# A change to a kernel

A Trainium2 kernel in raw Bass. Each change is traced through the code before it is run; then its result is given, and at the end why.

## The inputs

The reference program's inputs, by name, type and shape:

~~~text
x: float32 [4096, 128]
adj: float32 [4096, 4096]
L0_gnn_kernel: float32 [128, 128]
L0_gnn_bias: float32 [128]
L0_gnn_beta: float32 [4096]
L1_gnn_H_v: float32 [128, 1]
L2_gnn_W: float32 [128, 256]
L2_gnn_b: float32 [128]
L3_gnn_Wq: float32 [128, 128]
L3_gnn_bq: float32 [128]
L3_gnn_Wk: float32 [128, 128]
L3_gnn_bk: float32 [128]
L3_gnn_Wv: float32 [128, 128]
L3_gnn_bv: float32 [128]
L3_gnn_Ws: float32 [128, 128]
L3_gnn_bs: float32 [128]
L3_gnn_Wb: float32 [384, 1]
~~~

## The kernel

This version passes the check below. Parts that the changes do not touch are left out, as marked.

~~~python
from contextlib import ExitStack
import numpy as np
import concourse.bass as bass
from concourse import mybir
F32 = mybir.dt.float32
BF16 = mybir.dt.bfloat16
F16 = mybir.dt.float16
I32 = mybir.dt.int32
ALU = mybir.AluOpType
ACT = mybir.ActivationFunctionType
AX = mybir.AxisListType
P = 128
N = 4096
T = N // P
NB = 8
BW = N // NB
TB = BW // P
NQ = 4
MQ = T // NQ
SEEN = 2 * (NQ - 1)
H = 4
C = P // H
NC = N // P
QC = 4
QW = QC * P
# ... lines 26 to 32 stand in the diff
ZERO_ROW = NB * P * T * TB
FT = 8
GROUPS = T // FT
FIN_LINKS = 1 + 7 * GROUPS
EPS = 1e-5
NEG = -1e30
HIGH = 1e30
LOW = 0.1 * NEG
SCALE = float(np.float32(1.0) / np.float32(np.sqrt(C)))
def build(nc, x, adj_rows, k0, b0, beta, hv, w2, b2, wq, bq, wkvs, bkvs, wb, out, h1_table, h2_table, kv_table,
          adj_table, mask_table):
    ctx = ExitStack()
    with ctx:
        def sb(name, shape, dt=F32):
            return ctx.enter_context(nc.sbuf_tensor(name, shape, dt))
        def sem(name):
            return ctx.enter_context(nc.semaphore(name))
# ... lines 50 to 55 left out
        ident = sb("ident", [P, P])
# ... lines 57 to 77 left out
        work = sb("work", [P, 31240])
# ... lines 79 to 92 left out
        stage = sb("stage", [P, NBUF, QC], I32)
        node_flat = sb("node_flat", [P, FLAT * QC], I32)
# ... lines 95 to 105 left out
        step_at = sb("step_at", [P, STEPS])
        steps = sb("steps", [P, 1])
        stepsi = sb("stepsi", [P, 1], I32)
# ... lines 109 to 116 left out
        adj_flat = sb("adj_flat", [P, FLAT * QC], I32)
        pairs = sb("pairs", [P, 2 * NB + 1], I32)
        ring = work[:, 0:4 * 4096].rearrange("p (q m n) -> p q m n", q=NQ, m=MQ)
        selfterm = work[:, 16384:20480].rearrange("p (t f) -> p t f", t=T)
        degp = work[:, 20480:22528].rearrange("p (q n) -> p q n", q=NQ)
        half_sum = work[:, 16384:18432].rearrange("p (m n) -> p m n", m=MQ // 2)
        quarter_sum = work[:, 18432:19456].rearrange("p (m n) -> p m n", m=MQ // 4)
        hbeta = work[:, 19456:19968].rearrange("p (t f) -> p t f", t=TB)
        upd = work[:, 22528:23040].rearrange("p (t f) -> p t f", t=TB)
        inv = work[:, 23040:23044]
        ag = work[:, 30216:31240].rearrange("p (h c n) -> p h c n", h=4, c=HALF)
# ... lines 128 to 146 stand in the diff
        acc3 = work[:, 25344:29700].rearrange("p (t h c) -> p t h c", t=T + 1, h=H)
        fin = work[:, 8704:12800].rearrange("p (v t f) -> p v t f", v=4, t=FT)
        qT = work[:, 20480:24704]
# ... lines 150 to 157 stand in the diff
        flag_ready = sem("flag_ready")
        slot_seen = sem("slot_seen")
        place_done = sem("place_done")
        place_read = sem("place_read")
        coded_ready = sem("coded_ready")
        list_done = sem("list_done")
        list_out = sem("list_out")
        fold_done = sem("fold_done")
# ... lines 166 to 172 left out
        ag_all = sem("ag_all")
        padded = sem("padded")
        bounds_ready = sem("bounds_ready")
        staged = {k: sem(f"staged{k}") for k in range(4)}
        ag_full = [sem(f"ag_full{h}") for h in range(4)]
        ag_stored = [sem(f"ag_stored{h}") for h in range(4)]
        qv_ready = sem("qv_ready")
        qv_done = sem("qv_done")
# ... lines 181 to 188 stand in the diff
        mean_done = sem("mean_done")
        lgT_ready = sem("lgT_ready")
        lg_done = sem("lg_done")
        mx_ready = {k: sem(f"mx_ready{k}") for k in (1, 3)}
        e_ready = {k: sem(f"e_ready{k}") for k in (1, 3)}
        al_ready = {k: sem(f"al_ready{k}") for k in (1, 3)}
        eT_done = {k: sem(f"eT_done{k}") for k in (1, 3)}
        eT_out = {k: sem(f"eT_out{k}") for k in (1, 3)}
        eT_outd = sem("eT_outd")
# ... lines 198 to 200 left out
        cap_ready = sem("cap_ready")
        mk_ready = sem("mk_ready")
        mk_free = sem("mk_free")
        mk_stored = [sem(f"mk_stored{b}") for b in range(NBUF)]
# ... lines 205 to 209 left out
        oT_out = sem("oT_out")
        o_done = sem("o_done")
# ... lines 212 to 230 left out
        link_sum = sem("link_sum")
        slot_full = [sem(f"slot_full{q}") for q in range(NQ)]
        slot_used = [sem(f"slot_used{q}") for q in range(NQ)]
        slot_summed = [sem(f"slot_summed{q}") for q in range(NQ)]
        agg_done = sem("agg_done")
        agg_out = sem("agg_out")
        up_done = sem("up_done")
        up_used = sem("up_used")
# ... lines 239 to 245 stand in the diff
            primed += [mx_ready[k], e_ready[k], e_ready[k], al_ready[k], eT_done[k], eT_out[k]]
        link_ln = sem("link_ln")
        link_up = sem("link_up")
        link_m = sem("link_m")
        link_u = sem("link_u")
        NLD = 15
        def wait(eng, s, value):
            if isinstance(value, int) and value <= 0:
                return
            eng.wait_ge(s, value)
        def settle(eng):
            eng.nop(nofuse=True)
        def each_tile(eng, body, n=T):
            for b in range(TB):
                body(b, b)
            with eng.Fori(1, n // TB) as i:
                for b in range(TB):
                    body(TB * i + b, b)
        def overlapped(eng, head, tail, lead=1, n=T):
# ... lines 265 to 269 left out
            with eng.Fori(1, n // TB - 1) as i:
# ... lines 271 to 277 left out
        def rows_stored(eng, k, t, b):
            wait(eng, row_stored[b], 4 * T * (k - 1) + 4 * (t - b))
        def wide_row(v):
            return v.rearrange("p (a f) -> p a f", a=1).to_broadcast([P, FT, P])
        def turned_out(i):
            return 2 if i == 0 else 7 * i - 2
        def blended(i):
            return 11 + 7 * i if i < GROUPS - 1 else FIN_LINKS
        class Quad:
            def __init__(self, turn, b):
                self.turn, self.b, self.q = turn + b // NBUF, b % NBUF, NBUF * turn + b
# ... lines 289 to 304 stand in the diff
            def __init__(self, dve, s, per, turn=0):
                self.dve, self.s, self.per, self.base, self.n = dve, s, per, per * turn, 0
            def __call__(self, ins):
                self.n += 1
                assert self.n <= self.per
                ins.then_inc(self.s, 1)
                self.dve.wait_ge(self.s, self.base + self.n)
                settle(self.dve)
            def end(self):
                assert self.n == self.per, self.n
        @block.sync
        def _(sp):
# ... lines 317 to 357 left out
            def adj_read(eng, k, q):
                if k == 3:
                    eng.wait_ge(s_read, H * q + 1)
                else:
                    s, n = {1: (lgT_ready, 1), 2: (pv_done[2], 2)}[k]
                    eng.wait_ge(s, q + n)
            def load_adj(k):
                def load(g):
                    q, b = g.q, g.b
                    if k == 3:
                        t = quad_value(sp, quad_tile, q, T)
                        sp.dma_start(mk[:, b, :], mask_table[bass.ds(q * P, P), :]).then_inc(ac_full[k][b], 16)
                        sp.dma_start(qs[:, b, :], qT[:, bass.ds(t * P, P)]).then_inc(ac_full[k][b], 16)
                        return
                    sp.dma_start(ac[:, b, :, :], adj_table[bass.ds(q * P + P, P), :]
                                 .rearrange("p (c n) -> p c n", c=QC)).then_inc(ac_full[k][b], 16)
                def store_mask(g):
                    sp.wait_ge(mk_ready, g.q + 3)
                    settle(sp)
                    sp.dma_start(mask_table[bass.ds(g.q * P, P), :], mk[:, g.b, :]).then_inc(mk_stored[g.b], 16)
                def mask_stored(g):
                    sp.wait_ge(mk_stored[g.b], 16 * (g.turn + 1))
                    settle(sp)
                    sp.sem_inc(mk_free, 1)
                def step(g):
                    adj_read(sp, k, g.q)
                    load(g.ahead(NBUF - 1))
                    if k == 1:
                        store_mask(g)
                        mask_stored(g)
# ... lines 388 to 393 stand in the diff
                    for n in range(NBUF - 1):
                        sp.dma_start(mask_table[bass.ds((end.q + n) * P, P), :], mk[:, 0, :]).then_inc(mk_all, 16)
# ... lines 396 to 402 stand in the diff
            last = sp.value_load(pairs[0:1, 2 * NB:2 * NB + 1], min_val=1, max_val=QUADS // 2)
            for n in range(BEHIND):
                sp.dma_start(adj_table[bass.ds(last * (2 * P) + (n + 3) * P, P), :].rearrange("p (c n) -> p c n", c=QC),
                             zeros[:, :].rearrange("p (a n) -> p a n", a=1).to_broadcast([P, QC, P])).then_inc(pads, 16)
            store_rows(1)
            sp.wait_ge(tables_ready, 1)
            sp.wait_ge(pads, 16 * (5 + BEHIND))
# ... lines 410 to 417 left out
            for i in range(GROUPS):
                sp.wait_ge(link_e[3], blended(i))
                sp.dma_start(out[FT * P * i:FT * P * (i + 1), :].rearrange("(t p) f -> p t f", p=P),
                             x_sb[:, FT * i:FT * i + FT, :]).then_inc(fin_out, 16)
            sp.wait_ge(fin_out, 16 * GROUPS)
        @block.gpsimd
        def _(pool):
# ... lines 425 to 432 left out
            nc.gpsimd.iota(step_at[:, :], [[NBUF, STEPS]], 0, 0, True).then_inc(iotas, 1)
# ... lines 434 to 440 left out
            nc.gpsimd.memset(ident[:, :], 0.0).then_inc(cst, 1)
# ... lines 442 to 445 left out
            nc.gpsimd.affine_select(out=ident[:, :], in_=ident[:, :], compare_op=ALU.not_equal, fill=1.0,
# ... lines 447 to 461 left out
            def place_quad(i, n):
                nc.gpsimd.tensor_copy(stage[:, n, :], adj_flat[:, bass.ds(2 * QC * i + QC * n, QC)]).then_inc(staged[0], 1)
# ... lines 464 to 485 left out
            with pool.Fori(0, 2 * NB) as n:
                pool.wait_ge(list_read, 2 * n + 4)
                settle(pool)
                first = pool.value_load(pairs[0:1, bass.ds(n, 1)], min_val=0, max_val=QUADS // 2)
                end = pool.value_load(pairs[0:1, bass.ds(n + 1, 1)], min_val=1, max_val=QUADS // 2)
                with pool.Fori(first, end) as i:
                    gather_pair(i)
            last = pool.value_load(pairs[0:1, 2 * NB:2 * NB + 1], min_val=1, max_val=QUADS // 2)
            gather_pair(last)
            half_gathered(last + 1, 3)
            store_half(last, 3)
            for h in range(3):
                pool.wait_ge(ag_stored[h], 16 * last + 32)
                settle(pool)
            pool.wait_ge(ag_stored[3], 16 * last + 32)
            settle(pool)
            pool.sem_inc(ag_all, 1)
            def gather_nodes(k):
                rows, table = {1: (hg1, h1_table), 2: (hg2, h2_table), 3: (kvg, kv_table)}[k]
                def place_index(g):
                    nc.gpsimd.tensor_copy(stage[:, g.b, :], node_flat[:, bass.ds(QC * g.q, QC)]).then_inc(staged[k], 1)
                def gather(g):
                    q, b = g.q, g.b
                    pool.wait_ge(staged[k], q + 1)
                    settle(pool)
                    for c in range(QC):
                        nc.gpsimd.indirect_dma_start(
# ... lines 513 to 519 stand in the diff
                    settle(pool)
                    gather(g.ahead(NBUF - 1))
# ... lines 522 to 534 stand in the diff
            pool.wait_ge(pads, 16 * (5 + BEHIND))
            gather_nodes(1)
            gather_nodes(2)
            pool.wait_ge(link_e[2], T // FT)
            nc.gpsimd.memset(acc3, 0.0).then_inc(state_reset[3], 1)
            gather_nodes(3)
            pool.wait_ge(wb_ready, 1)
            pool.wait_ge(post_done[3], T)
            for i in range(GROUPS):
                rows = xr[:, FT * i:FT * i + FT, :]
                wait(pool, xz_ready, i - 1)
                nc.gpsimd.tensor_tensor(xw[:, i % 2, :, :], rows, wide_row(wb_bc[:, P:2 * P]), ALU.mult).then_inc(xw_ready, 1)
            for i in range(GROUPS):
                rows = slice(FT * i, FT * i + FT)
                nc.gpsimd.tensor_tensor(x_sb[:, rows, :], x_sb[:, rows, :], xr[:, rows, :], ALU.add).then_inc(xs_ready, 1)
            pool.wait_ge(xs_ready, GROUPS)
            for i in range(GROUPS):
                rows = slice(FT * i, FT * i + FT)
# ... lines 553 to 555 left out
        def _(act):
# ... lines 557 to 613 left out
            grown, nbest, alpha, part = (sm[:, 3 + NBUF * n:3 + NBUF * n + NBUF] for n in range(1, 5))
            def exps1(g):
# ... lines 616 to 619 left out
                nc.scalar.activation(alpha[:, b:b + 1], grown[:, b:b + 1], ACT.Exp).then_inc(al_ready[1], 1)
                nc.scalar.activation(e1[:, b % 2, :], ps[:, b % 2, :], ACT.Exp, bias=nbest[:, b:b + 1],
                                     accum_out=part[:, b:b + 1]).then_inc(e_ready[1], 1)
            def mask1(g):
                act.wait_ge(mk_free, g.q + 1)
                nc.scalar.activation(mk[:, g.b, :], ps[:, g.b % 2, :], ACT.Relu, bias=half_neg[:, 0:1],
                                     scale=-1.0).then_inc(mk_ready, 1)
            def turned1(g):
                act.wait_ge(eT_done[1], g.q + 2)
                act.wait_ge(pv_done[1], g.q + 2)
                nc.scalar.activation(eT[:, :, 0, :], ps[:, 3, :].rearrange("p (c n) -> p c n", c=QC),
                                     ACT.Copy).then_inc(eT_out[1], 1)
            def step1(g):
                turned1(g)
                exps1(g.ahead(1))
                mask1(g.ahead(1))
            use_exp()
            act.wait_ge(tables_ready, 1)
            exps1(Quad(0, 0))
            mask1(Quad(0, 0))
            each_quad(act, step1)
# ... lines 641 to 647 left out
            grown3, nbest3, alpha3, part3 = (sm[:, NBUF * H * (n + 1):NBUF * H * (n + 2)].rearrange("p (b h) -> p b h", b=NBUF)
# ... lines 649 to 660 left out
            def turned3(g, c):
                act.wait_ge(eT_done[3], QC * g.q + c + 2)
                act.wait_ge(pv_done[3], g.q + 2)
                nc.scalar.activation(eT[:, c, :, :], ps[:, 5, :].rearrange("p (h n) -> p h n", h=H),
                                     ACT.Copy).then_inc(eT_out[3], 1)
            def outputs3(g):
                act.wait_ge(pv_done[3], g.q + 3)
                act.wait_ge(o_done, g.q + 1)
                nc.scalar.activation(outT[:, :], ps[:, 7, 0:P], ACT.Copy).then_inc(oT_out, 1)
            def step3(g):
                turned3(g, 2)
                exps3(g.ahead(1), (1, 2, 3))
                rescale(g.ahead(1))
                outputs3(g)
                turned3(g.ahead(1), 0)
                keys(g.ahead(3))
                exps3(g.ahead(2), (0,))
            use_exp()
            keys(Quad(0, 0))
            keys(Quad(0, 1))
            exps3(Quad(0, 0), range(H))
            rescale(Quad(0, 0))
            turned3(Quad(0, 0), 0)
            keys(Quad(0, 2))
            exps3(Quad(0, 1), (0,))
            each_quad(act, step3)
            def row_sums(i):
                act.wait_ge(xw_ready, i + 1)
                for j in range(FT):
                    ins = nc.scalar.activation(xw[:, i % 2, j, :], xw[:, i % 2, j, :], ACT.Copy,
                                               accum_out=xz[:, FT * i + j:FT * i + j + 1])
                ins.then_inc(xz_ready, 1)
            def exps_of(i):
                zeds = zed3[:, FT * i:FT * i + FT]
# ... lines 695 to 702 left out
        def _(dve):
# ... lines 704 to 708 left out
            def moments(k, count):
                if count is not None:
# ... lines 711 to 716 left out
                link(nc.vector.tensor_tensor(d, d, d, ALU.mult))
                link(nc.vector.tensor_scalar(a, a, 1.0 / P, EPS, ALU.mult, ALU.add))
                link(nc.vector.scalar_tensor_tensor(v, d, 0.25, a, ALU.mult, ALU.add))
# ... lines 720 to 723 left out
                link(nc.vector.scalar_tensor_tensor(nmean[:, :], a, -0.5, rstd[:, :], ALU.mult, ALU.mult))
                link(nc.vector.tensor_copy(lnw[:, 1, :], rstd[:, :]))
                link.end()
                nc.vector.tensor_copy(lnw[:, 0, :], nmean[:, :]).then_inc(ln_ready, 1)
            def node_terms(k):
                def score(t, b):
                    dve.wait_ge(ht_ready[1], t + 1)
                    wait(dve, post_done[1], t)
                    nc.vector.tensor_tensor_reduce(out=junk, in0=h_t[:, b, 0:P], in1=hv_bc[:, :], scale=1.0,
                                                   scalar=0.0, op0=ALU.mult, op1=ALU.add,
                                                   accum_out=h_t[:, b, P:P + 1]).then_inc(post_done[1], 1)
                def products(t, b):
# ... lines 736 to 738 left out
                    if k == 2:
                        nc.vector.tensor_copy(kvrow[:, b, 0:P], ps[:, bank, P:2 * P])
                        ins = nc.vector.tensor_tensor(acc[:, t, :], ps[:, bank, 0:P], b2_bc[:, :], ALU.add)
# ... lines 742 to 752 left out
            def place(nb):
# ... lines 754 to 757 left out
                link(nc.vector.tensor_tensor_scan(flat(run), flat(gate), of_tile, 0.0, ALU.mult, ALU.add))
# ... lines 759 to 761 left out
                link(nc.vector.scalar_tensor_tensor(flat(pos), flat(flag), -2.0 * N, flat(pos), ALU.mult, ALU.add))
# ... lines 763 to 774 left out
                link(nc.vector.tensor_tensor_scan(ends4[:, :], ones[:, 0:TB], quads[:, :], last_end[:, 0:1],
                                                  ALU.mult, ALU.add))
                nc.vector.tensor_copy(ends[:, bass.ds(nb * TB + 1, TB)], ends4[:, :])
                link(nc.vector.tensor_copy(bounds[:, bass.ds(nb * TB + 1, TB)], ends4[:, :]))
                link(nc.vector.tensor_scalar(pairs[:, bass.ds(2 * nb + 1, 2)], bounds[:, bass.ds(nb * TB + 2, TB // 2, step=2)], 1,
                                             None, ALU.logical_shift_right))
                link.end()
            def code(nb, j):
# ... lines 783 to 790 left out
                nc.vector.tensor_tensor(coded[:, b, 0, :, :], coded[:, b, 1, :, :], iota_r[:, :]
                                        .rearrange("p (a m) -> p a m", a=1).to_broadcast([P, NC, T]), ALU.mult).then_inc(coded_ready, 1)
# ... lines 793 to 795 left out
            def lists(nb, j):
                n = nb * TB + j
                link = Link(dve, link_l, 1, n)
                begin = dve.value_load(bounds[0:1, bass.ds(n, 1)], min_val=0, max_val=QUADS - NP)
                place = bass.ds(QC * begin, NC)
# ... lines 801 to 804 left out
                nc.vector.scalar_tensor_tensor(idxf[:, 0, :], got, -0.5 * N, there, ALU.add, ALU.mult)
                link(nc.vector.scalar_tensor_tensor(idxf[:, 1, :], got, row0[:, bass.ds(n, 1)], there, ALU.add, ALU.mult))
                nc.vector.tensor_scalar(node_flat[:, place], idxf[:, 0, :], float(N), None, ALU.add)
                nc.vector.tensor_scalar(adj_flat[:, place], idxf[:, 1, :], float(TB), float(ZERO_ROW), ALU.mult,
                                        ALU.add).then_inc(list_read, 1)
                link.end()
            def number_quads():
# ... lines 812 to 817 left out
                link(nc.vector.tensor_tensor(qcmp[:, :, :], ends_in, qcmp[:, :, :], ALU.mult))
# ... lines 819 to 822 left out
                for n, (v, table) in enumerate(((tile, quad_tile), (first, quad_first))):
                    if n:
                        dve.wait_ge(qv_done, n)
                    for c in range(3):
                        ins = nc.vector.tensor_scalar(qdiag[:, c, :], ident[:, :], v[:, c:c + 1], None, ALU.mult)
# ... lines 828 to 830 left out
                link(nc.vector.tensor_scalar(cap[:, :], quad_first[:, :], LOW - HIGH, HIGH, ALU.mult, ALU.add))
                link(nc.vector.tensor_scalar(step_at[:, :], step_at[:, :], ends[:, T:T + 1], None, ALU.is_lt))
                link(nc.vector.tensor_reduce(steps[:, :], step_at[:, :], AX.X, ALU.add))
                link.end()
                nc.vector.tensor_copy(stepsi[:, :], steps[:, :]).then_inc(tables_ready, 1)
                dve.wait_ge(tables_ready, 1)
            def reduce_slot(nb, q):
# ... lines 838 to 847 left out
                link.end()
                nc.vector.tensor_tensor(degp[:, q, :], quarter_sum[:, 0, :], quarter_sum[:, 1, :],
                                        ALU.add).then_inc(slot_summed[q], 1)
            def update(nb):
# ... lines 852 to 858 left out
                for j in range(TB):
                    ins = nc.vector.scalar_tensor_tensor(upd[:, j, :], got[:, j, :], inv[:, j:j + 1],
                                                         x_sb[:, nb * TB + j, :], ALU.mult, ALU.add)
# ... lines 862 to 865 left out
                link.end()
                row_stats(1, nb)
            def block0(nb, last):
                for q in range(NQ):
                    reduce_slot(nb, q)
                    if last is not None:
                        if q == 0:
                            place(last)
                        else:
                            list_quarters(last, q - 1)
                        code(last, q)
                        if q > 1:
                            lists(last, q - 2)
# ... lines 879 to 882 left out
                if last is not None:
                    list_quarters(last, TB - 1)
                    lists(last, TB - 2)
                    lists(last, TB - 1)
# ... lines 887 to 896 left out
            link(nc.vector.tensor_tensor(halves, ident[:, 0:2 * NC], ident[:, 2 * NC:4 * NC], ALU.add))
            nc.vector.tensor_tensor(sel[:, :], halves[:, 0:NC], halves[:, NC:2 * NC], ALU.add)
            link(nc.vector.tensor_scalar(row0[:, :], row0[:, :], 0.5 * N * TB, 1.0 / TB, ALU.add, ALU.mult))
            link.end()
# ... lines 901 to 923 left out
            want = sm[:, 0:1]
            best, grown, nbest, alpha, part = (sm[:, 3 + NBUF * n:3 + NBUF * n + NBUF] for n in range(5))
            def logits(g):
                q, b = g.q, g.b
                adj_loaded(dve, 1, g)
                nodes_gathered(dve, 1, g)
                dve.wait_ge(lgT_ready, q + 1)
                wait(dve, lg_done, q)
                link = Link(dve, link_a, 1, q)
                link(nc.vector.tensor_scalar(neg, ac[:, b, :, :].rearrange("p c n -> p (c n)"), 0.0, NEG,
# ... lines 934 to 940 stand in the diff
                q, b = g.q, g.b
                old = best[:, (b - 1) % NBUF:(b - 1) % NBUF + 1]
                capped = cap[:, bass.ds(q, 1)]
                dve.wait_ge(lg_done, q + 2)
                link = Link(dve, link_m, 2, q)
                link(nc.vector.tensor_reduce(want, ps[:, b % 2, :], AX.X, ALU.max))
                link(nc.vector.scalar_tensor_tensor(best[:, b:b + 1], old, capped, want, ALU.min, ALU.max))
                link.end()
                nc.vector.scalar_tensor_tensor(grown[:, b:b + 1], old, capped, best[:, b:b + 1], ALU.min, ALU.subtract)
                nc.vector.tensor_scalar(nbest[:, b:b + 1], best[:, b:b + 1], -1.0, None, ALU.mult).then_inc(mx_ready[1], 1)
            def add_up(g):
                q, b = g.q, g.b
                t = quad_value(dve, quad_tile, q, T)
                total = totals[:, bass.ds(t, 1), :].rearrange("p t a -> p (t a)")
                dve.wait_ge(al_ready[1], q + 2)
                dve.wait_ge(e_ready[1], q + 3)
                settle(dve)
# ... lines 958 to 964 stand in the diff
            def finish1():
                link = Link(dve, link_e[1], 1 + GROUPS)
                def update(i):
                    for t in range(FT * i, FT * i + FT):
                        ins = nc.vector.scalar_tensor_tensor(x_sb[:, t, :], acc[:, t, :], rden[:, t, :], x_sb[:, t, :],
                                                             ALU.mult, ALU.add)
                    link(ins)
                link(nc.vector.reciprocal(rden[:, :, :], totals[:, 0:T, :]))
                for i in range(GROUPS):
                    update(i)
                    for t in range(FT * i, FT * i + FT):
                        ins = nc.vector.bn_stats(stats[:, t, :], x_sb[:, t, :])
# ... lines 977 to 984 stand in the diff
            dve.wait_ge(post_done[1], T + 1)
            nc.vector.memset(sm[:, 3:3 + NBUF], 0.0)
            nc.vector.memset(totals[:, :, :], 1.0)
            nc.vector.tensor_copy(acc, hmean.rearrange("p (a f) -> p a f", a=1)
                                  .to_broadcast([P, T + 1, P])).then_inc(state_reset[1], 1)
# ... lines 990 to 995 stand in the diff
            finish1()
            dve.wait_ge(stat_done2, 1)
            moments(2, None)
            node_terms(2)
            def step2(g):
                q, b = g.q, g.b
                t = quad_value(dve, quad_tile, q, T)
                dve.wait_ge(pv_done[2], q + 3)
                settle(dve)
                nc.vector.tensor_tensor(acc[:, t, :], acc[:, t, :], ps[:, b, 0:P], ALU.add).then_inc(pv_read[2], 1)
                dve.wait_ge(pv_read[2], q + 3)
                settle(dve)
            nc.vector.memset(acc[:, T:T + 1, :], 0.0).then_inc(state_reset[2], 1)
            dve.wait_ge(state_reset[2], 2)
            each_quad(dve, step2)
            with dve.Fori(0, T // FT) as i:
                link = Link(dve, link_e[2], 1, i)
                tiles = bass.ds(FT * i, FT)
                xs = x_sb[:, tiles, :]
                link(nc.vector.scalar_tensor_tensor(xs, acc[:, tiles, :], 0.0, xs, ALU.max, ALU.add))
                link.end()
                for j in range(FT):
                    ins = nc.vector.bn_stats(stats[:, FT * i + j, :], x_sb[:, FT * i + j, :])
                ins.then_inc(stat_done2, 1)
            dve.wait_ge(stat_done2, T // FT + 1)
            moments(3, None)
            node_terms(3)
            best3, grown3, nbest3, alpha3, part3, capped3 = (
                sm[:, NBUF * H * (n + 1):NBUF * H * (n + 2)].rearrange("p (b h) -> p b h", b=NBUF) for n in range(6))
            per_head = (lambda v, n: v.rearrange("p (h a) -> p h a", a=1).to_broadcast([P, H, n]))
            def scores(g):
# ... lines 1027 to 1033 stand in the diff
                    settle(dve)
                    nc.vector.tensor_tensor_reduce(out=e[:, b % 2, h, :], in0=ps[:, 1 + h, :], in1=mk[:, b, :], scale=1.0,
                                                   scalar=capped3[:, b, h:h + 1], op0=ALU.subtract, op1=ALU.max,
                                                   accum_out=best3[:, b, h:h + 1]).then_inc(s_read, 1)
            def maxima3(g):
                q, b = g.q, g.b
                dve.wait_ge(s_read, H * q + H + 1)
                settle(dve)
                nc.vector.tensor_tensor(grown3[:, b, :], capped3[:, b, :], best3[:, b, :], ALU.subtract)
                nc.vector.tensor_scalar(nbest3[:, b, :], best3[:, b, :], -SCALE, None, ALU.mult).then_inc(mx_ready[3], 1)
                nc.vector.tensor_scalar(capped3[:, (b + 1) % NBUF, :], best3[:, b, :], cap[:, bass.ds(q + 1, 1)], None,
                                        ALU.min).then_inc(cap_ready, 1)
            def turned3(g, c):
                dve.wait_ge(eT_done[3], QC * g.q + c + 2)
                dve.wait_ge(pv_done[3], g.q + 2)
                nc.vector.tensor_copy(eT[:, c, :, :], ps[:, 6, :].rearrange("p (h n) -> p h n", h=H)).then_inc(eT_outd, 1)
            def add_up3(g):
# ... lines 1051 to 1058 left out
                link(nc.vector.tensor_tensor(heads, heads, per_head(alpha3[:, b, :], C + 1), ALU.mult))
                link.end()
                nc.vector.tensor_tensor(total, total, part3[:, b, :], ALU.add)
                dve.wait_ge(o_done, q + 2)
# ... lines 1063 to 1067 left out
            def finish3():
# ... lines 1069 to 1071 left out
                def zeds(i):
                    return zed3[:, FT * i:FT * i + FT]
                def outputs(i):
                    tiles = slice(FT * i, FT * i + FT)
                    link(nc.vector.tensor_tensor(out_of(i).rearrange("p t (c h) -> p t h c", h=H),
                                                 acc3[:, tiles, :, 0:C],
                                                 rden3[:, tiles, :].rearrange("p t (h a) -> p t h a", a=1)
                                                 .to_broadcast([P, FT, H, C]), ALU.mult))
                    link(nc.vector.tensor_tensor(prodw, out_of(i), wide_row(wb_bc[:, 0:P]), ALU.mult))
                    link(nc.vector.tensor_reduce(zeds(i), prodw, AX.X, ALU.add))
                    dve.wait_ge(xz_ready, i + 1)
                    nc.vector.tensor_tensor(zeds(i), zeds(i), xz[:, FT * i:FT * i + FT], ALU.add).then_inc(z_ready, 1)
                def blend(i):
                    tiles = slice(FT * i, FT * i + FT)
# ... lines 1086 to 1089 left out
                    link(nc.vector.tensor_tensor(out_of(i), xr[:, tiles, :], zeds(i).rearrange("p (t a) -> p t a", a=1)
                                                 .to_broadcast([P, FT, P]), ALU.mult))
# ... lines 1092 to 1098 left out
                link.end()
            def step3(g):
                turned3(g, 3)
                scores(g.ahead(2))
                maxima3(g.ahead(2))
                turned3(g.ahead(1), 1)
                add_up3(g)
            nc.vector.tensor_tensor(wb_bc[:, 0:P], wb_bc[:, 0:P], wb_bc[:, 2 * P:3 * P], ALU.add)
            nc.vector.tensor_tensor(wb_bc[:, P:2 * P], wb_bc[:, P:2 * P], wb_bc[:, 2 * P:3 * P],
                                    ALU.subtract).then_inc(wb_ready, 1)
            nc.vector.memset(sm[:, NBUF * H:2 * NBUF * H], 0.0)
            dve.wait_ge(state_reset[3], 2)
            nc.vector.memset(acc3[:, :, :, C:C + 1], 1.0).then_inc(state_reset[3], 1)
# ... lines 1112 to 1122 stand in the diff
        @block.tensor
        def _(pe):
            mm = nc.tensor.matmul
            pe.wait_ge(cst, 5)
            pe.wait_ge(iotas, 12)
            pe.wait_ge(ld, 16 * NLD)
            def project(k):
                def add_rows(t, b):
                    pe.wait_ge(ht_ready[1], t + 1)
                    mm(ps[:, 6, 0:P], ones[:, :], h_t[:, b, 0:P], start=isinstance(t, int) and t == 0,
                       stop=False).then_inc(mean_done, 1)
                def turn(t, b):
                    pe.wait_ge(ht_ready[k], t + 1)
                    wait(pe, hT_ready, T * (k - 2) + t - 1)
                    nc.tensor.transpose(ps[:, b % 2, 0:P], h_t[:, b, 0:P], ident[:, :]).then_inc(tr_done, 1)
                def multiply(t, b):
# ... lines 1139 to 1141 left out
                    if k == 2:
                        ins = mm(ps[:, bank, 0:2 * P], rows, w2_sb[:, :, :].rearrange("p a o -> p (a o)"), start=True, stop=True)
                    else:
                        wait(pe, q_out, t - 1)
                        mm(ps[:, bank, 0:3 * P], rows, wkvs_sb[:, :], start=True, stop=True)
                        ins = mm(ps[:, bank + 2, 0:P], wq_sb[:, :], rows, start=True, stop=True)
# ... lines 1148 to 1150 left out
                else:
                    overlapped(pe, turn, multiply)
            def places(nb):
# ... lines 1154 to 1156 left out
                mm(ps[:, 5, 128:256], tri[:, :], flags, start=True, stop=True)
                mm(ps[:, 5, 256:384], ones_b[:, :], flags, start=True, stop=True).then_inc(place_done, 1)
            def a_list(nb, j):
# ... lines 1160 to 1162 left out
                for m in range(T):
                    g = m % 4
                    ins = mm(ps[NC * g:NC * g + NC, 7 if j % 2 else 3, 0:P], coded[:, j % 2, 0, :, m], onehot[:, j % 2, :, m],
                             start=(m < 4), stop=(m >= T - 4))
                ins.then_inc(list_done, 1)
            def fold(nb, j):
                pe.wait_ge(list_out, nb * TB + j + 1)
                mm(ps[:, 7 if j % 2 else 3, P:P + NC], quarters[:, j % 2, :], sel[:, :], start=True, stop=True).then_inc(fold_done, 1)
            def block0(nb, last):
                pe.wait_ge(agg_out, 1 + nb)
                if last is not None:
                    places(last)
                for q in range(NQ):
                    pe.wait_ge(slot_full[q], 16 * (nb + 1))
                    for m in range(MQ):
                        ins = mm(ps[:, 0, :], h_sb[:, q * MQ + m, :], ring[:, q, m, :],
# ... lines 1179 to 1181 left out
                    else:
                        pe.wait_ge(hbeta_ready, nb + 1)
                        for j in range(TB):
                            ins = mm(ps[:, 0, j * P:(j + 1) * P], hbeta[:, j, :], ident[:, :], start=False, stop=(j == TB - 1))
                        ins.then_inc(agg_done, 1)
                    if last is not None:
                        if q:
                            fold(last, q - 1)
                        if q < NQ - 1:
                            a_list(last, q)
                for q in range(NQ):
                    pe.wait_ge(slot_summed[q], nb + 1)
                for j in range(TB):
                    for q in range(NQ):
                        ins = mm(ps[:, 6, j:j + 1], degp[:, q, j * P:(j + 1) * P], ones[:, 0:1],
                                 start=(q == 0), stop=(q == NQ - 1))
                ins.then_inc(deg_done, 1)
                if last is not None:
                    a_list(last, NQ - 1)
                pe.wait_ge(up_used, 1 + nb)
                pe.wait_ge(agg_out, nb + 2)
                for j in range(TB):
                    ins = mm(ps[:, 1, j * P:(j + 1) * P], aggT[:, j * P:(j + 1) * P], k0_sb[:, :], start=True, stop=True)
                ins.then_inc(up_done, 1)
                if last is not None:
                    fold(last, NQ - 1)
# ... lines 1208 to 1218 left out
            mm(ps[:, 6, 0:P], zeros[:, :], ident[:, :], start=False, stop=True).then_inc(mean_done, 1)
            for n in range(2):
                pe.wait_ge(qv_ready, n + 1)
                if n:
                    pe.wait_ge(link_q, 7)
                mm(ps[:, 1, 0:3 * P], ones[:, :], qdiag[:, :, :].rearrange("p c n -> p (c n)"), start=True,
                   stop=True).then_inc(qv_done, 1)
            pe.wait_ge(tables_ready, 1)
            def logits(g):
                q, b = g.q, g.b
# ... lines 1229 to 1235 stand in the diff
                pe.wait_ge(e_ready[1], q + 3)
                pe.wait_ge(eT_out[1], q + 1)
                for c in range(QC):
                    ins = nc.tensor.transpose(ps[:, 3, c * P:(c + 1) * P], e1[:, b % 2, c * P:(c + 1) * P], ident[:, :])
                ins.then_inc(eT_done[1], 1)
                logits(g.ahead(1))
                pe.wait_ge(eT_out[1], q + 2)
# ... lines 1243 to 1249 stand in the diff
            project(2)
            pe.wait_ge(post_done[2], T)
            def neighbours(g):
                q, b = g.q, g.b
                adj_loaded(pe, 2, g)
                nodes_gathered(pe, 2, g)
                pe.wait_ge(pv_read[2], q + 1)
                for c in range(QC):
                    ins = mm(ps[:, b, 0:P], ac[:, b, c, :], hg2[:, b, c, :], start=(c == 0), stop=(c == QC - 1))
                ins.then_inc(pv_done[2], 1)
            def step2(g):
                neighbours(g.ahead(1))
            neighbours(Quad(0, 0))
            each_quad(pe, step2)
            project(3)
# ... lines 1265 to 1278 stand in the diff
                    rows = slice(C * h, C * h + C)
                    mm(ps[:, 1 + h, :], qs[rows, b, :], kT[rows, :], start=True, stop=True).then_inc(s_done, 1)
            def turn_exps(g, chunks):
                q, b = g.q, g.b
                pe.wait_ge(e_ready[3], H * q + H + 2)
                for c in chunks:
                    pe.wait_ge(eT_outd if c % 2 else eT_out[3], 2 * q + c // 2 + 1)
                    for h in range(H):
                        ins = nc.tensor.transpose(ps[:, 5 + c % 2, h * P:(h + 1) * P], e[:, b % 2, h, c * P:(c + 1) * P],
                                                  ident[:, :])
                    ins.then_inc(eT_done[3], 1)
            def values(g):
                q, b = g.q, g.b
                pe.wait_ge(pv_read[3], q + 2)
                for c in range(QC):
                    pe.wait_ge(eT_outd if c % 2 else eT_out[3], 2 * q + c // 2 + 2)
                    for h in range(H):
                        ins = mm(ps[C * h:C * h + C, 7, 0:P], kvg[:, b, c, P + C * h:P + C * h + C], eT[:, c, h, :],
                                 start=(c == 0), stop=(c == QC - 1))
                ins.then_inc(pv_done[3], 1)
            def turn_outputs(g):
                pe.wait_ge(oT_out, g.q + 2)
                pe.wait_ge(pv_read[3], g.q + 2)
                nc.tensor.transpose(ps[:, 7, P:2 * P], outT[:, :], ident[:, :]).then_inc(o_done, 1)
            def step3(g):
                turn_exps(g, (2, 3))
                scores(g.ahead(2))
                values(g)
# ... lines 1307 to 1318 stand in the diff
    i = {n: np.asarray(v) for n, v in inputs.items()}
    blocks = i["adj"].reshape(NB, TB, P, T, P).transpose(0, 4, 3, 1, 2).reshape(ZERO_ROW, P)
    blocks = np.concatenate([blocks, np.zeros((P, P), blocks.dtype)])
    arrays = {
        "x": i["x"], "adj_rows": blocks,
        "k0": i["L0_gnn_kernel"], "b0": i["L0_gnn_bias"], "beta": i["L0_gnn_beta"],
        "hv": i["L1_gnn_H_v"], "w2": np.ascontiguousarray(i["L2_gnn_W"].T), "b2": i["L2_gnn_b"],
# ... lines 1326 to 1342 left out
~~~

## The check

Each version is built for the chip and then run in the instruction-level simulator with its race detector on. The run must end, and the outputs must be finite and agree with the reference within bounds. A version can fail by a data race, a semaphore race, a deadlock, NaN or inf, wrong values, a read of memory that it has not written, or a refusal by the build. The simulator fills memory that was never written with NaN and refuses most reads of bytes that still belong to an earlier tile.

## Change 1, to the kernel above

~~~diff
--- before.py
+++ after.py
@@ -26,7 +26,7 @@
 HALF = QC // 2
 NP = N // QW
 QUADS = T * NP
-NBUF = 4
+NBUF = 6
 STEPS = -(-QUADS // NBUF)
 BEHIND = 2 * (NBUF - 1)
 FLAT = QUADS + 2 * NBUF
@@ -128,19 +128,20 @@
         onehot = work[:, 23048:27144].bitcast(F16).rearrange("p (b s m) -> p b s m", b=2, s=P)
         coded = work[:, 27144:29192].bitcast(F16).rearrange("p (b v c m) -> p b v c m", b=2, v=2, c=NC)
         quarters = work[:, 29192:29448].rearrange("p (b s) -> p b s", b=2)
-        ac = work[:, 0:2048].rearrange("p (b c n) -> p b c n", b=NBUF, c=QC)
-        hg1 = work[:, 2048:4112].rearrange("p (b c f) -> p b c f", b=NBUF, c=QC)
-        hg2 = work[:, 2048:4096].rearrange("p (b c f) -> p b c f", b=NBUF, c=QC)
-        kvg = work[:, 2048:6144].rearrange("p (b c f) -> p b c f", b=NBUF, c=QC)
-        neg = work[:, 6144:6656]
-        lgT = work[:, 6656:8704].rearrange("p (b c n) -> p b c n", b=NBUF, c=QC)
+        ac = work[:, 0:3072].rearrange("p (b c n) -> p b c n", b=NBUF, c=QC)
+        hg1 = work[:, 3072:6168].rearrange("p (b c f) -> p b c f", b=NBUF, c=QC)
+        hg2 = work[:, 3072:6144].rearrange("p (b c f) -> p b c f", b=NBUF, c=QC)
+        kvg = work[:, 0:6144].rearrange("p (b c f) -> p b c f", b=NBUF, c=QC)
+        neg = work[:, 6168:6680]
+        lgT = work[:, 6680:7704].rearrange("p (b c n) -> p b c n", b=2, c=QC)
         e = work[:, 8704:12800].rearrange("p (b h m) -> p b h m", b=2, h=H)
         e1 = e[:, :, 0, :]
         eT = work[:, 12800:14848].rearrange("p (c h n) -> p c h n", c=QC, h=H)
         kT = work[:, 14848:15360]
-        outT, hmean, sm = (work[:, 15360 + P * n:15360 + P * n + P] for n in range(3))
-        qs = work[:, 16384:16896].rearrange("p (b n) -> p b n", b=NBUF)
-        mk = work[:, 16896:17920].bitcast(BF16).rearrange("p (b n) -> p b n", b=NBUF)
+        outT, hmean = (work[:, 15360 + P * n:15360 + P * n + P] for n in range(2))
+        sm = work[:, 15616:16384]
+        qs = work[:, 16384:17152].rearrange("p (b n) -> p b n", b=NBUF)
+        mk = work[:, 17152:18688].bitcast(BF16).rearrange("p (b n) -> p b n", b=NBUF)
         junk = work[:, 24704:24832]
         kvrow = work[:, 6656:7680].rearrange("p (b f) -> p b f", b=TB)
         acc = work[:, 25344:29568].rearrange("p (t f) -> p t f", t=T + 1)
@@ -150,8 +151,8 @@
         xr = h_sb
         rden3 = work[:, 29700:29700 + H * T].rearrange("p (t h) -> p t h", h=H)
         zed3, xz = (work[:, 29956 + T * n:29956 + T * (n + 1)] for n in range(2))
-        xw = work[:, 18432:20480].rearrange("p (b t f) -> p b t f", b=2, t=FT)
-        prodw = work[:, 6656:7680].rearrange("p (t f) -> p t f", t=FT)
+        xw = work[:, 6144:8192].rearrange("p (b t f) -> p b t f", b=2, t=FT)
+        prodw = work[:, 18688:19712].rearrange("p (t f) -> p t f", t=FT)
         ps = ctx.enter_context(nc.psum_tensor("ps", [P, 8, 512], F32))
         ld = sem("ld")
         iotas = sem("iotas")
@@ -181,8 +182,9 @@
         tables_ready = sem("tables_ready")
         row_stored = [sem(f"row_stored{b}") for b in range(TB)]
         q_out = sem("q_out")
-        ac_full = {k: [sem(f"ac_full{k}_{b}") for b in range(NBUF)] for k in (1, 2, 3)}
-        hg_full = {k: [sem(f"hg_full{k}_{b}") for b in range(NBUF)] for k in (1, 2, 3)}
+        ac_full = {k: [sem(f"ac_full{k}_{b}") for b in range(NBUF)] for k in (1, 2)}
+        hg_full = {k: [sem(f"hg_full{k}_{b}") for b in range(NBUF)] for k in (1, 2)}
+        ac_full[3], hg_full[3] = ac_full[1], hg_full[1]
         link_a = sem("link_a")
         link_e = {k: sem(f"link_e{k}") for k in (1, 2, 3)}
         state_reset = {k: sem(f"state_reset{k}") for k in (1, 2, 3)}
@@ -239,7 +241,7 @@
         deg_done = sem("deg_done")
         primed = [flag_ready, flag_ready, slot_seen, agg_out, up_used, up_done, deg_done, place_read,
                   list_read, list_read, list_done, list_done, kT_done, kT_out, s_done, s_read,
-                  oT_out, o_done, lgT_ready, lg_done, cap_ready, eT_outd, mk_ready, mk_ready, mk_free, mk_free, mk_free, mk_free]
+                  oT_out, o_done, lgT_ready, lg_done, cap_ready, eT_outd, mk_ready, mk_ready] + [mk_free] * NBUF
         for k in (1, 2, 3):
             primed += [pv_done[k], pv_done[k], pv_read[k], pv_read[k], state_reset[k]]
         for k in (1, 3):
@@ -289,16 +291,22 @@
             def ahead(self, n):
                 turn = self.turn + (self.b + n) // NBUF if (self.b + n) // NBUF else self.turn
                 return Quad(turn, (self.b + n) % NBUF)
-        def each_quad(eng, body):
-            last = eng.value_load(stepsi[0:1, 0:1], min_val=1, max_val=STEPS)
+        def turns_of(eng):
+            return eng.value_load(stepsi[0:1, 0:1], min_val=1, max_val=STEPS)
+        def each_quad(eng, body, last=None):
+            last = turns_of(eng) if last is None else last
             with eng.Fori(0, last) as i:
                 for b in range(NBUF):
                     body(Quad(i, b))
             return last
-        def adj_loaded(eng, k, g):
-            eng.wait_ge(ac_full[k][g.b], (32 if k == 3 else 16) * (g.turn + 1))
-        def nodes_gathered(eng, k, g):
-            eng.wait_ge(hg_full[k][g.b], 16 * QC * (g.turn + 1))
+        def loads_of_layer_1(g, turns):
+            return turns + (1 if g.b < NBUF - 1 else 0)
+        def adj_loaded(eng, k, g, turns=None):
+            done = 16 * loads_of_layer_1(g, turns) if k == 3 else 0
+            eng.wait_ge(ac_full[k][g.b], (32 if k == 3 else 16) * (g.turn + 1) + done)
+        def nodes_gathered(eng, k, g, turns=None):
+            done = 16 * QC * loads_of_layer_1(g, turns) if k == 3 else 0
+            eng.wait_ge(hg_full[k][g.b], 16 * QC * (g.turn + 1) + done)
         def quad_value(eng, table, q, most):
             return eng.value_load(table[0:1, bass.ds(q, 1)], min_val=0, max_val=most)
         class Link:
@@ -388,6 +396,7 @@
                 for b in range(NBUF - 1):
                     load(Quad(0, b))
                 steps = each_quad(sp, step)
+                turns = steps
                 if k == 1:
                     end = Quad(steps, 0)
                     sp.wait_ge(mk_ready, end.q + 3)
@@ -396,7 +405,7 @@
                     sp.wait_ge(mk_all, 16 * (NBUF - 1))
                     settle(sp)
                 for b in range(NBUF - 1):
-                    adj_loaded(sp, k, Quad(steps, b))
+                    adj_loaded(sp, k, Quad(steps, b), turns)
                     settle(sp)
             sp.wait_ge(list_read, T + 2)
             settle(sp)
@@ -513,7 +522,7 @@
                             out=rows[:, b, c, :], out_offset=None, in_=table,
                             in_offset=bass.IndirectOffsetOnAxis(ap=stage[:, b, c:c + 1], axis=0)).then_inc(hg_full[k][b], 16)
                 def step(g):
-                    nodes_gathered(pool, k, g)
+                    nodes_gathered(pool, k, g, turns)
                     settle(pool)
                     place_index(g.ahead(NBUF))
                     pool.wait_ge(pv_done[k], g.q + 2)
@@ -522,13 +531,14 @@
                 for b in range(NBUF):
                     place_index(Quad(0, b))
                 pool.wait_ge(tables_ready, 1)
+                turns = turns_of(pool)
                 for b in range(TB):
                     pool.wait_ge(row_stored[b], 4 * T * k)
                 for b in range(NBUF - 1):
                     gather(Quad(0, b))
-                steps = each_quad(pool, step)
+                steps = each_quad(pool, step, turns)
                 for b in range(NBUF - 1):
-                    nodes_gathered(pool, k, Quad(steps, b))
+                    nodes_gathered(pool, k, Quad(steps, b), turns)
                     settle(pool)
                 pool.wait_ge(staged[k], Quad(steps, NBUF).q)
                 settle(pool)
@@ -934,7 +944,7 @@
                                              ALU.is_equal, ALU.mult))
                 link.end()
                 for c in range(QC):
-                    ins = nc.vector.scalar_tensor_tensor(lgT[:, b, c, :], ac[:, b, c, :], hg1[:, b, c, P:P + 1],
+                    ins = nc.vector.scalar_tensor_tensor(lgT[:, b % 2, c, :], ac[:, b, c, :], hg1[:, b, c, P:P + 1],
                                                          neg[:, c * P:(c + 1) * P], ALU.mult, ALU.add)
                 ins.then_inc(lgT_ready, 1)
             def maxima(g):
@@ -958,7 +968,7 @@
                 nc.vector.scalar_tensor_tensor(total, total, alpha[:, b:b + 1], part[:, b:b + 1], ALU.mult, ALU.add)
                 dve.wait_ge(pv_done[1], q + 3)
                 settle(dve)
-                nc.vector.scalar_tensor_tensor(acc[:, t, :], acc[:, t, :], alpha[:, b:b + 1], ps[:, 4 + b, 0:P], ALU.mult,
+                nc.vector.scalar_tensor_tensor(acc[:, t, :], acc[:, t, :], alpha[:, b:b + 1], ps[:, 4 + b % 4, 0:P], ALU.mult,
                                                ALU.add).then_inc(pv_read[1], 1)
                 dve.wait_ge(pv_read[1], q + 3)
                 settle(dve)
@@ -977,8 +987,8 @@
                 ins.then_inc(stat_done2, 1)
                 link.end()
             def step1(g):
-                logits(g.ahead(1))
                 maxima(g.ahead(1))
+                logits(g.ahead(2))
                 add_up(g)
             dve.wait_ge(mean_done, T + 1)
             nc.vector.tensor_scalar(hmean, ps[:, 6, 0:P], 1.0 / N, None, ALU.mult).then_inc(post_done[1], 1)
@@ -990,6 +1000,7 @@
             dve.wait_ge(state_reset[1], 2)
             logits(Quad(0, 0))
             maxima(Quad(0, 0))
+            logits(Quad(0, 1))
             end = Quad(each_quad(dve, step1), 0)
             dve.wait_ge(e_ready[1], end.q + 3)
             settle(dve)
@@ -1027,7 +1038,7 @@
                 q, b = g.q, g.b
                 if not isinstance(q, int):
                     dve.wait_ge(eT_done[3], QC * q - QC + 1)
-                adj_loaded(dve, 3, g)
+                adj_loaded(dve, 3, g, turns3)
                 dve.wait_ge(cap_ready, q + 2)
                 for h in range(H):
                     dve.wait_ge(s_done, H * q + h + 2)
@@ -1112,11 +1123,12 @@
             dve.wait_ge(state_reset[3], 3)
             nc.vector.tensor_scalar(capped3[:, 0, :], best3[:, NBUF - 1, :], cap[:, 0:1], None, ALU.min).then_inc(cap_ready, 1)
             nc.vector.memset(qT[:, T * P:(T + 1) * P], 0.0).then_inc(post_done[3], 1)
+            turns3 = turns_of(dve)
             for b in range(2):
                 scores(Quad(0, b))
                 maxima3(Quad(0, b))
             turned3(Quad(0, 0), 1)
-            end = Quad(each_quad(dve, step3), 0)
+            end = Quad(each_quad(dve, step3, turns3), 0)
             dve.wait_ge(e_ready[3], H * end.q + H + 3)
             settle(dve)
             finish3()
@@ -1229,7 +1241,7 @@
                 pe.wait_ge(lgT_ready, q + 2)
                 pe.wait_ge(mk_ready, q + 1)
                 for c in range(QC):
-                    ins = nc.tensor.transpose(ps[:, b % 2, c * P:(c + 1) * P], lgT[:, b, c, :], ident[:, :])
+                    ins = nc.tensor.transpose(ps[:, b % 2, c * P:(c + 1) * P], lgT[:, b % 2, c, :], ident[:, :])
                 ins.then_inc(lg_done, 1)
             def step1(g):
                 q, b = g.q, g.b
@@ -1243,7 +1255,7 @@
                 pe.wait_ge(pv_read[1], q + 1)
                 nodes_gathered(pe, 1, g)
                 for c in range(QC):
-                    ins = mm(ps[:, 4 + b, 0:P], eT[:, c, 0, :], hg1[:, b, c, 0:P], start=(c == 0), stop=(c == QC - 1))
+                    ins = mm(ps[:, 4 + b % 4, 0:P], eT[:, c, 0, :], hg1[:, b, c, 0:P], start=(c == 0), stop=(c == QC - 1))
                 ins.then_inc(pv_done[1], 1)
             logits(Quad(0, 0))
             each_quad(pe, step1)
@@ -1265,14 +1277,14 @@
             pe.wait_ge(post_done[3], T)
             def turn_rows(g):
                 q, b = g.q, g.b
-                nodes_gathered(pe, 3, g)
+                nodes_gathered(pe, 3, g, turns3)
                 pe.wait_ge(kT_out, q + 1)
                 for c in range(QC):
                     ins = nc.tensor.transpose(ps[:, 0, c * P:(c + 1) * P], kvg[:, b, c, 0:P], ident[:, :])
                 ins.then_inc(kT_done, 1)
             def scores(g):
                 q, b = g.q, g.b
-                adj_loaded(pe, 3, g)
+                adj_loaded(pe, 3, g, turns3)
                 pe.wait_ge(kT_out, q + 2)
                 pe.wait_ge(s_read, H * q + 1)
                 for h in range(H):
@@ -1307,12 +1319,13 @@
                 turn_exps(g.ahead(1), (0, 1))
                 turn_rows(g.ahead(3))
                 turn_outputs(g)
+            turns3 = turns_of(pe)
             for b in range(2):
                 turn_rows(Quad(0, b))
                 scores(Quad(0, b))
             turn_rows(Quad(0, 2))
             turn_exps(Quad(0, 0), (0, 1))
-            each_quad(pe, step3)
+            each_quad(pe, step3, turns3)
 def kernel(**inputs):
     import concourse.bacc as bacc
     from concourse.bass_utils import run_bass_kernel_spmd
~~~

### Trace

1. Hunks in order.
 - `NBUF` goes from 4 to 6, so `STEPS` is 43, `BEHIND` 10 and `FLAT` 268.
 - Views of `work` are resized and moved: `ac`, `hg1`, `hg2`, `kvg`, `neg`, `lgT` (now 2 buffers), `sm`, `qs`, `mk`, `xw`, `prodw`.
 - `ac_full[3]` and `hg_full[3]` become aliases of layer 1's semaphores.
 - `mk_free` is primed NBUF times.
 - `turns_of`, `loads_of_layer_1` and an offset in the load waits are new; SP, Pool, DVE and PE each pass their own `turns`.
 - `lgT` is indexed `b % 2`, PSUM `4 + b % 4`.
 - DVE's `step1` runs `maxima` before `logits`, with a lead of 2.

2. Shapes. `ac` is 6·4·128 = 3072. `hg1` is 6·4·129 = 3096, ending at 6168. `hg2` is 3072. `kvg` is 6·4·256 = 6144. `neg` ends at 6680, and `lgT` 2·4·128 ends at 7704. `sm` needs 24·7 = 168 in layer 3 and has 768. `qs` is 768; `mk` is 1536 words, or 3072 bf16 = 6·512. `xw` is 2048 and `prodw` 1024. Every rearrange divides, and no operand has a new dtype or memory.

3. Does `kvg` at 0:6144 now trample `ac`, which it did not overlap before? SP's trailing layer-2 loads are awaited by `adj_loaded(sp, k, Quad(steps, b), turns)` for b = 0..4. Pool gathers layer 3 only after `link_e[2]` and `pool.wait_ge(row_stored[b], 4 * T * k)`. PE's last `neighbours` reads precede `project(3)` on its queue, and those products feed the stored rows. Layer 3 loads only `mk` and `qs` on SP, so nothing writes `ac` beside `kvg`.

4. Does `xw` at 6144:8192 meet `kvrow` (6656:7680), `neg` or `lgT`? Pool writes `xw` after `gather_nodes(3)`, which waited for all row stores, and after `post_done[3]` reaches T. `neg` and `lgT` are dead since layer 1, and `kvg` stops at 6144. `prodw` at 18688 begins where `mk` ends. `ring` and `quarter_sum`, which also hold some of these words, belong to layer 0.

5. Two `lgT` buffers: can DVE overwrite a buffer that PE still reads? `lg_done` is primed 1, so it is n+2 after PE's `logits(n)`. DVE's `wait(dve, lg_done, q)` therefore means n = q-2 is done, which is the earlier tenant of slot q%2. At q = 2: value 2, PE logits(0) done. At q = 6: b = 0, slot 0, needs 4. Six is even, so parity survives the turn. `neg` is single; `dve.wait_ge(lgT_ready, q + 1)` orders it after logits(q-1).

6. PSUM banks. b = 0..5 gives 4,5,6,7,4,5, then 4,5 again: quads 4 and 6 share bank 4 at distance 2. `pv_read[1]` is primed 2, so it is n+3 after `add_up(n)`; PE's `pe.wait_ge(pv_read[1], q + 1)` means add_up(q-2) is done. For q = 6 it needs 7, which is add_up(4). Distance two is exactly covered, and q-1 always lies in another bank. Layer 2's `ps[:, b, 0:P]` takes banks 0..5, within 8, and follows `post_done[2]` at T.

7. Does the new DVE order deadlock? Prologue: logits(0), maxima(0), logits(1). Step q: maxima(q+1) needs PE logits(q+1), which needs DVE logits(q+1), already done in step q-1 or the prologue, and exps(q), which needs maxima(q). logits(q+2) needs PE logits(q) and loads issued at SP and Pool step q-3. Pool's step there needs PV(q-4); SP's needs logits(q-4) and earlier masks. add_up(q) needs PV(q), which follows PE logits(q+1). No edge points back.

8. The tail of layer 1 now has logits(6s+1), reading `ac` slot 1. Its data exist, since loads run to quad 6s+4. Can SP reload slot 1 for layer 2 early? `mk_ready` at end.q+3 shows only mask(6s), which no longer follows logits(6s+1). But layer 2's loop in `load_adj` needs `pv_done[2]`, hence gathers after `row_stored[b]` at 8·T. If `store_rows(2)` came after that loop on SP, the loop could never advance. So the rows are stored first, and they derive from `finish1`, after logits(6s+1). The call lines themselves (410 to 417) are left out.

9. Shared semaphores. Layer-1 loads per slot: the prologue fills 0..4; each turn adds one to every slot through `ahead(5)`. So slots 0..4 get turns+1 and slot 5 gets turns, as `turns + (1 if g.b < NBUF - 1 else 0)` says. Layer 3 adds 32 (`mk` and `qs`) or 64 per load. For s = 3, slot 0, turn 0: `ac_full` must reach 64+32 = 96; slot 5: 48+32 = 80. Could a layer-1 increment arrive in layer 3? Trailing loads are awaited on SP and Pool; slot 5's last load is consumed by logits(6s-1), and its last gather by Pool's own step. None is left over. For k = 1 and 2 `done` is 0, so a `None` turns is never used.

10. Are the registers local? SP uses `turns = steps`, Pool `turns_of(pool)` after `tables_ready`, and DVE and PE load `turns3` before first calling the closures. Each is that engine's own value.

11. Slot reuse. Pool's gather(q+5) waits `pv_done[k]` at q+2, meaning PV(q-1), the tenant of slot (q+5)%6. SP for k = 3 waits `s_read` at 4q+1: scores(q-1). `mask1(q)` waits `mk_free` at q+1; with six primed, that is store(q-6). `best` at b = 0 reads slot 5, set by `sm[:, 3:3 + NBUF]`; `best3[:, NBUF - 1]` lies in the memset 24:48.

12. Padding. Furthest prefetch is 6s+4 ≤ nq+9; pads write quads 2·last+2 to 2·last+11, at least nq+10. `place_index` reaches quad 263 of 268. Masks 6s..6s+4 are written by the NBUF-1 stores from slot 0. The quad tables are computed 384 wide. The DRAM sizes and the fill of `node_flat` are left out.

13. Space and semaphores. `stage`, `node_flat` and `adj_flat` grow 160 bytes and `step_at` shrinks 84, so the growth is small. Semaphores go from 28 to 30 in these groups; the Trainium skill's overview gives 256 per core, and the total cannot be formed here.

14. Weighing. No fault closed against the change. The riskiest new access is PE's write of bank 4 at distance two, closed by `pe.wait_ge(pv_read[1], q + 1)`; next is the wider `kvg` over `ac`, closed by the `row_stored` wait. What remains are unseen table sizes and the semaphore total. The forecast is a pass.

Verdict before the run: it passes the check (chance of passing: 83 in 100).

### Result

The version passed the check. It also gave the right result on a Trainium2 chip.

## Why change 1 passed

A near version read memory that it had not written, or went out of bounds:

~~~text
RuntimeError: Attempt to read data for sbuf tensor stepsi (id: 63) accessed memory that's uninitialized
~~~

From that version to this one:

~~~diff
--- before.py
+++ after.py
@@ -522,5 +522,4 @@
                             out=rows[:, b, c, :], out_offset=None, in_=table,
                             in_offset=bass.IndirectOffsetOnAxis(ap=stage[:, b, c:c + 1], axis=0)).then_inc(hg_full[k][b], 16)
-                turns = turns_of(pool)
                 def step(g):
                     nodes_gathered(pool, k, g, turns)
@@ -533,4 +532,5 @@
                     place_index(Quad(0, b))
                 pool.wait_ge(tables_ready, 1)
+                turns = turns_of(pool)
                 for b in range(TB):
                     pool.wait_ge(row_stored[b], 4 * T * k)
~~~

The easiest place to break is the new Pool read of the turn count. Layer 3 now shares layer 1's semaphores, so `nodes_gathered` adds an offset built from `turns`, and Pool needs that value before its loop. The value lies in `stepsi`, which DVE writes once, late: `nc.vector.tensor_copy(stepsi[:, :], steps[:, :]).then_inc(tables_ready, 1)`. In `gather_nodes`, `pool.wait_ge(tables_ready, 1)` comes first and `turns = turns_of(pool)` follows, so the load finds the written word.

The near version put `turns = turns_of(pool)` above `def step(g)`. A `value_load` is issued where the call stands, before that wait. Its run reports that `stepsi` was read while uninitialized; the message names no engine, but the differing lines make Pool's first load, in `gather_nodes(1)`, the likely one. What a chip would read there is not run.

The rule is that a read on one engine must be ordered after the write on the other engine, here by a wait on the increment of the engine that writes. It comes from the language's account of unsynchronized engines; the message shows the breach. The other loads are covered in print: PE and ACT each have their own `wait_ge(tables_ready, 1)`, DVE waits after its write, and SP reuses `steps` from its loop, after its own `tables_ready` wait.

The trace in hindsight. The forecast was right. Step 10 holds the deciding fact, `turns_of(pool)` after `tables_ready`, but asks only whether registers are local; it does not name the write of `stepsi`, and step 14 ranks a PSUM bank as riskiest instead.

False in step 5, if read as a semaphore count: "At q = 6: b = 0, slot 0, needs 4". `wait(dve, lg_done, q)` needs 6; with one primed, that is PE's logits(4). The closure stands.

False in step 8: "no longer follows logits(6s+1)". With the old lead of 1, DVE's logits stopped at the end quad, so logits(6s+1) is new.

Incomplete in step 4: the list of other tenants omits `selfterm` (16384:20480) and `hbeta` (19456:19968), which also cover words of `prodw`.

Step 8 infers the place of `store_rows(2)`, whose call is in left-out lines; step 12 leaves DRAM sizes and step 13 the semaphore total open. The pass, and the correct chip run, settle these for the tested input.

To carry over. When a change makes an engine load a count earlier than its loop did, find the instruction that writes the count and check that the new load is ordered after it, as here by this engine's wait on its increment.
